# A change to a kernel

A Trainium2 kernel in raw Bass. Each change is traced through the code before it is run; then its result is given, and at the end why.

## The inputs

From the reference program:

~~~python
kernel_name = 'mk_seq_postln_d1_jaxref_r4_79ec0b'
_drawn_inputs = setup_inputs
def setup_inputs(seed: int=0):
    np.random.seed(seed)
    _w = jnp.asarray
    def _L0_attn_setup():
        import jax, jax.numpy as jnp
        import numpy as np
        H = 16
        DK = 128
        DV = 128
        M = 64
        EPS = 1e-05
        CLAMP = 32.0
        ROPE_BASE = 10000.0
        def _rope(x, cos, sin):
            x1, x2 = jnp.split(x, 2, axis=-1)
            return jnp.concatenate([x1 * cos - x2 * sin, x2 * cos + x1 * sin], axis=-1)
        key = jax.random.key(seed)
        ks = jax.random.split(key, 9)
        B, T, D = (1, 512, 512)
        sc = 0.02
        return {'hidden_states': jax.random.normal(ks[0], (B, T, D), jnp.float32), 'Wq': jax.random.normal(ks[1], (H * DK, D), jnp.float32) * sc, 'Wk': jax.random.normal(ks[2], (H * DK, D), jnp.float32) * sc, 'Wv': jax.random.normal(ks[3], (H * DV, D), jnp.float32) * sc, 'Wg': jax.random.normal(ks[4], (H * DV, D), jnp.float32) * sc, 'Wo': jax.random.normal(ks[5], (D, H * DV), jnp.float32) * sc, 'Ws1': jax.random.normal(ks[6], (16, D), jnp.float32) * sc, 'Ws2': jax.random.normal(ks[7], (H * M, 16), jnp.float32) * sc, 'bs2': jnp.zeros((H * M,), jnp.float32), 'g_norm_weight': jnp.ones((DV,), jnp.float32)}
    _L0_attn_in = _L0_attn_setup()
    def _L0_ffn_setup():
        import jax, jax.numpy as jnp
        import numpy as np
        key = jax.random.key(seed)
        k1, k2, k3, k4 = jax.random.split(key, 4)
        B, S, D_IN, D_OUT = (4, 1024, 512, 512)
        x = jax.random.normal(k1, (B, S, D_IN), dtype=jnp.float32)
        weight = jax.random.normal(k2, (D_OUT, D_IN), dtype=jnp.float32) * 0.02
        scale_weight = jax.random.uniform(k3, (D_OUT,), dtype=jnp.float32, minval=0.5, maxval=1.5)
        bias = jax.random.normal(k4, (D_OUT,), dtype=jnp.float32) * 0.02
        return {'x': x, 'weight': weight, 'scale_weight': scale_weight, 'bias': bias}
    _L0_ffn_in = _L0_ffn_setup()
    _d = {'L0_attn_hidden_states': _L0_attn_in['hidden_states'], 'L0_attn_Wq': _L0_attn_in['Wq'], 'L0_attn_Wk': _L0_attn_in['Wk'], 'L0_attn_Wv': _L0_attn_in['Wv'], 'L0_attn_Wg': _L0_attn_in['Wg'], 'L0_attn_Wo': _L0_attn_in['Wo'], 'L0_attn_Ws1': _L0_attn_in['Ws1'], 'L0_attn_Ws2': _L0_attn_in['Ws2'], 'L0_attn_bs2': _L0_attn_in['bs2'], 'L0_attn_g_norm_weight': _L0_attn_in['g_norm_weight'], 'L0_ffn_weight': _L0_ffn_in['weight'], 'L0_ffn_scale_weight': _L0_ffn_in['scale_weight'], 'L0_ffn_bias': _L0_ffn_in['bias']}
    _x0 = _d['L0_attn_hidden_states']
    _d['L0_attn_hidden_states'] = jax.random.normal(jax.random.fold_in(jax.random.key(seed), 1), (4, 512, 512), dtype=_x0.dtype)
    del _x0
    return _d
def setup_inputs(seed=0):
    import zlib
    import numpy as np
    out = dict(_drawn_inputs(seed))
    spreads = {'L0_attn_bs2': (0.0, 0.8), 'L0_attn_g_norm_weight': (1.0, 0.2)}
    factors = {'L0_attn_Wq': 8.0,
     'L0_attn_Wk': 8.0,
     'L0_attn_Ws1': 8.0,
     'L0_attn_Ws2': 8.0,
     'L0_ffn_bias': 3.39}
    for name, (base, spread) in spreads.items():
        noise = np.random.default_rng([zlib.crc32(name.encode()), seed]).standard_normal(out[name].shape)
        drawn = base * np.exp(spread * noise) if base else spread * noise
        out[name] = jnp.asarray(drawn.astype(out[name].dtype))
    for name, factor in factors.items():
        out[name] = (out[name] * factor).astype(out[name].dtype)
    return out
~~~

## The kernel

This version passes the check below. Parts that the changes do not touch are left out, as marked.

~~~python
from contextlib import ExitStack
import concourse.bass as bass
from concourse import mybir
P = 128
BATCH, T, D = 4, 512, 512
HEADS, DK, DV, M = 16, 128, 128, 64
RANK = 16
HG = 4
GROUPS = HEADS // HG
CB = T // P
CHUNKS = BATCH * CB
STEPS = GROUPS * CHUNKS
KT = D // P
F = HG * DK
H = HG * M
CLAMP, EPS = 32.0, 1e-5
SCALE = DK ** -0.5
WQ, WK, WV, WG, WO = range(5)
F32 = mybir.dt.float32
F32R = mybir.dt.float32r
ALU = mybir.AluOpType
ACT = mybir.ActivationFunctionType
AX = mybir.AxisListType
SMALL = {}
# ... lines 25 to 28 left out
SMALL_COLS = SMALL["ws2"][1]
def gated_slot_attention_block(nc, hs_cols, hs_rows, w_groups, ws1, small_in, ffn_w, ffn_scale, ffn_bias, out):
    with ExitStack() as ctx:
        def sb(name, cols, dt=F32):
            return ctx.enter_context(nc.sbuf_tensor(name, [P, cols], dt))
        def bank(name):
            return ctx.enter_context(nc.psum_tensor(name, [P, 512], F32))
        def sem(name):
            return ctx.enter_context(nc.semaphore(name))
        u_dram = nc.dram_tensor("u_scratch", (CHUNKS, P, P), F32, kind="Internal").ap()
        x_dram = nc.dram_tensor("x_scratch", (1 + CHUNKS + STEPS, P, D), F32, kind="Internal").ap()
# ... lines 40 to 53 left out
        masked, o_sq, qT, kT = [batch_raw[0][:, F * k:F * k + F] for k in range(4)]
        v = [batch_raw[1][:, F * k:F * k + F] for k in (0, 1)]
        gate = [batch_raw[1][:, F * k:F * k + F] for k in (2, 3)]
        prob, okT = ws1_raw[:, 0:H], ws1_raw[:, H:2 * H]
        s_clip, *es = [ws2_raw[:, H * k:H * k + H] for k in range(1, 4)]
        hs_raw = [sb(f"hs_raw{s}", KT * P) for s in range(2)]
        hs_hi = [sb(f"hs_hi{s}", KT * P, F32R) for s in range(2)]
        hs_lo = [sb(f"hs_lo{s}", KT * P, F32R) for s in range(2)]
        u_part = [sb(f"u_part{s}", P, F32R) for s in range(2)]
        rope_a, rope_b, q_rot = sb("rope_a", F), sb("rope_b", F), sb("q_rot", F)
        k_rot = [sb(f"k_rot{s}", F) for s in range(2)]
        es_hi = [sb(f"es_hi{s}", H, F32R) for s in range(2)]
        es_lo = [sb(f"es_lo{s}", H, F32R) for s in range(2)]
        esT = sb("esT", H)
        enzT = sb("enzT", H)
        cumsT = [sb(f"cumsT{s}", H) for s in range(2)]
        ok_max, p_sum, sum_sq = sb("ok_max", HG), sb("p_sum", HG), sb("sum_sq", HG)
        eps_sum, var, rms = sb("eps_sum", HG), sb("var", HG), sb("rms", HG)
        pT, states = sb("pT", H), sb("states", 2 * H)
        s1, s2 = states[:, 0:H], states[:, H:2 * H]
        o_gated = sb("o_gated", F)
        oT_hi, oT_lo = sb("oT_hi", F, F32R), sb("oT_lo", F, F32R)
        part = [sb(f"part{s}", D) for s in range(2)]
        bank_qv, bank_kg, bank_t, bank_a, bank_c, bank_e = [
            bank(n) for n in ("bank_qv", "bank_kg", "bank_t", "bank_a", "bank_c", "bank_e")]
        s1_acc, s2_acc = bank_c[:, 0:H], bank_c[:, H:2 * H]
        esT_acc, cumsT_acc = [bank_e[:, :].rearrange("p (r k t) -> p r k t", r=2, k=2)[:, :, k, :] for k in range(2)]
        bank_wo = ctx.enter_context(nc.psum_tensor("bank_wo", [P, 1024], F32))
        bank_s, bank_o = bank_wo[:, 0:512], bank_wo[:, 512:1024]
        slots_acc = okT_acc = bank_wo[:, H:2 * H]
        ok_acc = bank_wo[:, 512:512 + H]
        def w2_of(h):
            start = 512 * (h % 2) + P * (h // 2)
            return bank_wo[:, start:start + P]
        def o_of(h):
            start = 512 * (h % 2) + H + P * (h // 2)
            return bank_wo[:, start:start + P]
        def okT_of(h):
            rows, at = slice(64 * (h % 2), 64 * (h % 2) + 64), H + P * (h // 2)
            return bank_wo[rows, at:at + P]
        def paired(bank_half):
            return bank_wo[:, :].rearrange("p (e k r x) -> p e k r x", e=2, k=2, x=P)[:, :, bank_half, :, :]
        def by_parity(ap):
            return ap.rearrange("p (r e x) -> p e r x", e=2, x=P)
        LAST = 4
        bias_row = rope_b
        def quarters(t):
            return [t[:, D * s:D * s + D] for s in range(LAST)]
# ... lines 102 to 105 left out
        FIRST, SECOND = 0, 1
        STATS, MEAN_VAR, VAR_EPS, NEG_MEAN, RSTD, SHIFT, ROWS = range(7)
# ... lines 108 to 121 left out
        q_mm, k_mm, v_mm, g_mm, s_mm, out_mm = [sem(n) for n in ("q_mm", "k_mm", "v_mm", "g_mm", "s_mm", "out_mm")]
        a_mm, okT_mm, w2_mm, o_mm, states_mm, sumT_mm = [
            sem(n) for n in ("a_mm", "okT_mm", "w2_mm", "o_mm", "states_mm", "sumT_mm")]
        qT_mm, kT_mm, pT_mm, ok_mm, oT_mm = [sem(n) for n in ("qT_mm", "kT_mm", "pT_mm", "ok_mm", "oT_mm")]
        q_turned, q_summed, k_turned, k_summed = [sem(n) for n in ("q_turned", "q_summed", "k_turned", "k_summed")]
        qT_made, kT_made, v_made, states_made, a_masked, w2_masked = [
            sem(n) for n in ("qT_made", "kT_made", "v_made", "states_made", "a_masked", "w2_masked")]
        th_made, gate_made, s_clipped, es_made, es_hi_made, es_lo_made, esT_made, cumsT_made = [
            sem(n) for n in ("th_made", "gate_made", "s_clipped", "es_made", "es_hi_made", "es_lo_made",
                             "esT_made", "cumsT_made")]
        ok_scaled, ok_maxed, ok_shifted, prob_made, prob_summed, pT_made = [
            sem(n) for n in ("ok_scaled", "ok_maxed", "ok_shifted", "prob_made", "prob_summed", "pT_made")]
# ... lines 134 to 136 left out
        oT_hi_made, oT_lo_made, part_made = sem("oT_hi_made"), sem("oT_lo_made"), sem("part_made")
# ... lines 138 to 146 left out
        U_STORES = BATCH // 2
        LOOP_STORES = [U_STORES + STEPS // 2 + 1, U_STORES + STEPS // 2]
        def done(u, c, ahead=0):
            return u * CB + (c + 1 + ahead)
        def carried(u, c):
            return u * (CB - 1) + (c + 1)
        def all_steps_in_line(body):
            for u in range(GROUPS * BATCH):
                g, b = divmod(u, BATCH)
                last = b == BATCH - 1
                changes = last and g < GROUPS - 1
                for c in range(CB):
                    body(u, g, b, c, changes, CB if changes or not last else CB - 1 - c)
        SLOT = {WQ: 1, WK: 0, WV: 1, WG: 0, WO: 0}
        def raw_in(m, g, b=0):
            if m == WO:
                return g * 6 + b + 3
            if SLOT[m] == 0:
                return g * 6 + (1 if m == WK else 2)
            return g * 2 + (1 if m == WQ else 2)
        def next_raw_in(m, g):
            return g * 6 + (7 if m == WK else 8) if SLOT[m] == 0 else g * 2 + (3 if m == WQ else 4)
        FFN_RAW_IN = 2 * GROUPS + 1
        def per_head(ap, n=HG):
            return ap.rearrange("p (h x) -> p h x", h=n)
        def over_heads(ap, n=HG):
            return ap.unsqueeze(1).broadcast_to([P, n, ap.shape[1]])
        def over_columns(ap, n):
            return ap.unsqueeze(2).broadcast_to([P, ap.shape[1], n])
        def last_phase(eng, lag_max, tick, before=LAST, after={}):
            for t in range(LAST, before):
                tick(t, t % LAST)
                if t in after:
                    after[t]()
            with eng.Fori(before // LAST, CHUNKS // LAST) as r:
                for s in range(LAST):
                    tick(r * LAST + s, s)
            for t in range(CHUNKS, CHUNKS + lag_max):
                tick(t, t % LAST)
        def staged(t, s, lag):
            return t - lag, (s - lag) % LAST, not isinstance(t, int) or 0 <= t - lag < CHUNKS
# ... lines 188 to 190 left out
            def load_batch(b):
                sp.dma_start(batch_raw[b % 2][:, :].rearrange("p (c x) -> p c x", c=CB),
                             hs_cols[CB * b:CB * b + CB].rearrange("c p x -> p c x")).then_inc(batch_in[b % 2], 16)
            def store_u(b):
                sp.wait_ge(u_made, b + 1)
                sp.dma_start(u_dram[CB * b:CB * b + CB].rearrange("c p t -> p c t"),
                             part[b % 2][:, :].rearrange("p (c t) -> p c t", c=CB)).then_inc(stored[b % 2], 16)
            def load_hs(slot, chunk):
                sp.dma_start(hs_raw[slot][:, :], hs_cols[chunk]).then_inc(hs_in[slot], 16)
            def load_u(slot, chunk):
                sp.dma_start(u_part[slot][:, :].bitcast(F32), u_dram[chunk]).then_inc(u_in[slot], 16)
            def load_x(slot, row):
                sp.dma_start(part[slot][:, :], row).then_inc(part_in[slot], 16)
            def load_w(m, g):
                sp.dma_start(w_raw[SLOT[m]][:, :], w_groups[g, m]).then_inc(w_in[SLOT[m]], 16)
            def w_split(count):
                sp.wait_ge(w_hi_made, count)
                sp.wait_ge(w_lo_made, count)
# ... lines 209 to 234 left out
            def load_row(j, s):
                sp.dma_start(x_row[s], x_dram[j + (1 + STEPS)]).then_inc(x_in[s], 16)
            def row_free(j):
                sp.wait_ge(norm_sems[FIRST][ROWS], j + (1 - LAST))
# ... lines 239 to 292 left out
        def _(pool):
# ... lines 294 to 300 left out
            def hs_split(slot, n):
                pool.wait_ge(hs_hi_made, n)
                pool.tensor_tensor(hs_lo[slot][:, :], hs_raw[slot][:, :], hs_hi[slot][:, :].bitcast(F32),
                                   ALU.subtract).then_inc(hs_lo_made, 1)
            def q_sum(n):
                pool.wait_ge(q_turned, n)
                pool.tensor_tensor(q_rot[:, :], rope_a[:, :], rope_b[:, :], ALU.add).then_inc(q_summed, 1)
            def k_sum(slot, n):
                pool.wait_ge(k_turned, n)
                pool.tensor_tensor(k_rot[slot][:, :], rope_a[:, :], rope_b[:, :], ALU.add).then_inc(k_summed, 1)
            def es_split(slot, n):
                pool.wait_ge(es_hi_made, n)
                pool.tensor_tensor(es_lo[slot][:, :], es[slot][:, :], es_hi[slot][:, :].bitcast(F32),
                                   ALU.subtract).then_inc(es_lo_made, 1)
# ... lines 315 to 319 left out
            pool.wait_ge(zeroed, 3)
            def tick(t, s):
                j, slot, there = staged(t, s, 2)
                if there:
                    pool.wait_ge(norm_sems[FIRST][ROWS], j + 1)
                    pool.tensor_tensor(x1_bias[slot], x1[slot], bias_row[:, :], ALU.add).then_inc(biased_made, 1)
                for which, lag in ((FIRST, 0), (SECOND, 4)):
                    j, slot, there = staged(t, s, lag)
                    if there:
                        var_eps, rstd = norms[which][VAR_EPS][slot], norms[which][RSTD][slot]
                        pool.wait_ge(norm_sems[which][VAR_EPS], j + 1)
                        pool.tensor_tensor(rstd[:, :], var_eps[:, :], minus_half[:, 0:1], ALU.pow
                                           ).then_inc(norm_sems[which][RSTD], 1)
            def step(u, g, b, c, last, left):
                pool.wait_ge(o_gated_made, done(u, c))
                pool.wait_ge(var_made, done(u, c))
                pool.tensor_tensor(rms[:, :], var[:, :], minus_half[:, :], ALU.pow).then_inc(rms_made, 1)
                pool.wait_ge(rms_made, done(u, c))
                pool.tensor_tensor(per_head(o_gated[:, :]), per_head(o_gated[:, :]), over_columns(rms[:, :], DV),
                                   ALU.mult).then_inc(o_norm_made, 1)
                if left:
                    q_sum(done(u, c, 1))
# ... lines 342 to 358 left out
            pool.tensor_tensor(per_head(o_gated[:, :]), per_head(o_gated[:, :]), over_columns(rms[:, :], DV),
                               ALU.mult).then_inc(o_norm_made, 1)
            last_phase(pool, 4, tick)
        @block.scalar
        def _(act):
            def copy(dst, src, scale=1.0):
                return act.activation(dst, src, ACT.Copy, scale=scale)
            def split_u(b):
                u_bank = bank_a if b % 2 else bank_s
                act.wait_ge(u_mm, b + 1)
                if b >= 2:
                    act.wait_ge(stored[b % 2], 16 * (b // 2))
                if b:
                    act.wait_ge(u_made, b)
                copy(oT_hi[:, :], u_bank[:, :])
                copy(part[b % 2][0:RANK, :].bitcast(F32R), u_bank[0:RANK, :])
                copy(part[b % 2][64:64 + RANK, :].bitcast(F32R), u_bank[64:64 + RANK, :]).then_inc(u_hi_made, 1)
            def w_split(m, loads):
                act.wait_ge(w_in[SLOT[m]], 16 * loads)
                copy(w_hi[m][:, :], w_raw[SLOT[m]][:, :]).then_inc(w_hi_made, 1)
            def hs_split(slot, n_in):
                act.wait_ge(hs_in[slot], n_in)
                copy(hs_hi[slot][:, :], hs_raw[slot][:, :]).then_inc(hs_hi_made, 1)
            def exp_s(slot, n):
                act.wait_ge(s_clipped, n)
                act.activation(es[slot][:, :], s_clip[:, :], ACT.Exp).then_inc(es_made, 1)
                act.wait_ge(es_made, n)
                copy(es_hi[slot][:, :], es[slot][:, :]).then_inc(es_hi_made, 1)
            def from_bank(dst, src, wait, n, made):
                act.wait_ge(wait, n)
                copy(dst, src).then_inc(made, 1)
            def two(ap):
                return ap.rearrange("p (r t) -> p r t", r=2)
            def turned(slot, n, first):
                act.wait_ge(sumT_mm, n)
                copy(two(esT[:, :]), esT_acc).then_inc(esT_made, 1)
                if first:
                    copy(two(cumsT[slot][:, :]), cumsT_acc).then_inc(cumsT_made, 2)
                else:
                    for r in range(2):
                        act.activation(cumsT[slot][:, P * r:P * r + P], cumsT_acc[:, r, :], ACT.Identity,
                                       bias=cumsT[1 - slot][:, P * r + P - 1:P * r + P]).then_inc(cumsT_made, 1)
            act.wait_ge(ones_set, 2)
            hs_split(0, 16)
            split_u(0)
            w_split(WQ, raw_in(WQ, 0))
            split_u(1)
            act.wait_ge(const_in, 16)
            copy(ident_keep[:, 0:P], ident).then_inc(consts_made, 1)
            copy(ident_keep[:, P:2 * P], keep).then_inc(consts_made, 1)
            copy(ws2_part[0:64, :], ws2_raw[0:64, :]).then_inc(ws2_made, 1)
            copy(ws2_low[64:128, :], ws2_raw[64:128, :]).then_inc(ws2_made, 1)
            w_split(WK, raw_in(WK, 0))
            w_split(WV, raw_in(WV, 0))
# ... lines 413 to 419 left out
            from_bank(v[0][:, :], bank_qv[:, :], v_mm, 1, v_made)
            act.wait_ge(g_mm, 1)
            act.activation(gate[0][:, :], bank_kg[:, :], ACT.Tanh, scale=0.5).then_inc(th_made, 1)
            turned(0, 1, True)
            from_bank(kT[:, :], bank_t[:, :], kT_mm, 1, kT_made)
            def rows(which, j, slot, src, dst):
                neg_mean, rstd, shift = [norms[which][k][slot] for k in (NEG_MEAN, RSTD, SHIFT)]
                act.wait_ge(norm_sems[which][RSTD], j + 1)
                act.activation(shift[:, :], neg_mean[:, :], ACT.Copy, scale=rstd[:, 0:1]
                               ).then_inc(norm_sems[which][SHIFT], 1)
                act.wait_ge(norm_sems[which][SHIFT], j + 1)
                act.activation(dst, src, ACT.Identity, bias=shift[:, 0:1], scale=rstd[:, 0:1]
                               ).then_inc(norm_sems[which][ROWS], 1)
            def tick(t, s):
                j, slot, there = staged(t, s, 1)
                if there:
                    act.wait_ge(x1T_mm, j + 1)
                    copy(x1T_hi[slot], banks_T[slot][:, :]).then_inc(x1T_hi_made, 1)
                j, slot, there = staged(t, s, 0)
                if there:
                    rows(FIRST, j, slot, x_row[slot], x1[slot])
                j, slot, there = staged(t, s, 4)
                if there:
                    if not isinstance(j, int) or j >= LAST:
                        act.wait_ge(z_out[slot], (j - slot) * (16 // LAST))
                    rows(SECOND, j, slot, y_row[slot], z[slot])
                    act.wait_ge(norm_sems[SECOND][ROWS], j + 1)
                    act.dma_start(out[j], z[slot]).then_inc(z_out[slot], 16)
            def step(u, g, b, c, last, left):
# ... lines 449 to 454 left out
                act.wait_ge(ok_shifted, i)
                act.activation(prob, prob, ACT.Exp).then_inc(prob_made, 1)
                if last and c == 2:
                    act.wait_ge(q_mm, n)
# ... lines 459 to 467 left out
                if c == 0:
                    act.wait_ge(out_mm, i)
                    act.wait_ge(w_in[0], raw_in(WO, g, b) * 16)
                    copy(wo_hi[:, :], w_raw[0][:, :], gn).then_inc(wo_hi_made, 1)
                if left:
                    turned((c + 1) % 2, n, c == CB - 1)
                    if last and c == 2:
                        w_split(WV, next_raw_in(WV, g))
                    act.wait_ge(g_mm, n)
                    act.activation(gate[(c + 1) % 2][:, :], bank_kg[:, :], ACT.Tanh, scale=0.5).then_inc(th_made, 1)
                    from_bank(kT[:, :], bank_t[:, :], kT_mm, n, kT_made)
                if left == CB - 2:
                    act.wait_ge(wf_scaled_made, KT)
                    copy(wf_hi[:, :], w_raw[1][:, :]).then_inc(wf_hi_made, 1)
                if not left:
                    tick(1, 1)
                    tick(2, 2)
                act.wait_ge(o_mm, i)
                act.activation(by_parity(o_sq[:, :]), paired(1), ACT.Square).then_inc(o_squared, 1)
                if c < CB - 1:
                    from_bank(states[:, :], bank_c[:, :], states_mm, carried(u, c), states_made)
            all_steps_in_line(step)
            tick(3, 3)
            from_bank(oT_hi[:, :], bank_t[:, :], oT_mm, STEPS + 1, oT_hi_made)
            last_phase(act, 4, tick, before=2 * LAST)
        @block.vector
        def _(dve):
            def minus_hi(dst, src, hi):
                return dve.tensor_tensor(dst, src, hi.bitcast(F32), ALU.subtract)
            def split_u(b):
                dve.wait_ge(u_hi_made, b + 1)
                u_bank = bank_a if b % 2 else bank_s
                for q in (32, 96):
                    last = minus_hi(part[b % 2][q:q + RANK, :].bitcast(F32R), u_bank[q:q + RANK, :],
                                    oT_hi[q:q + RANK, :])
                last.then_inc(u_made, 1)
            def rotate(chunk, bank_in, turned, n):
                halves = "p (r x) -> p r x"
                x = bank_in[:, :].rearrange(halves, x=DK // 2)
                dve.tensor_tensor(rope_a[:, :].rearrange(halves, x=DK // 2), x,
                                  over_heads(cos_t[:, 64 * chunk:64 * chunk + 64], 2 * HG), ALU.mult)
                sins = sin_t[:, 128 * chunk:128 * chunk + 128]
                for half in range(2):
                    x = bank_in[:, :].rearrange("p (h e x) -> p h e x", e=2, x=DK // 2)[:, :, 1 - half, :]
                    y = rope_b[:, :].rearrange("p (h e x) -> p h e x", e=2, x=DK // 2)[:, :, half, :]
                    last = dve.tensor_tensor(y, x, over_heads(sins[:, 64 * half:64 * half + 64]), ALU.mult)
                last.then_inc(turned, 1)
            def rotate_q(chunk, n, first=False):
                dve.wait_ge(q_mm, n)
                if not first:
                    dve.wait_ge(k_summed, n - 1)
                rotate(chunk, bank_qv, q_turned, n)
            def rotate_k(chunk, n):
                dve.wait_ge(k_mm, n)
                dve.wait_ge(q_summed, n)
                rotate(chunk, bank_kg, k_turned, n)
            def w_split(m, n):
                dve.wait_ge(w_hi_made, n)
                minus_hi(w_lo[m][:, :], w_raw[SLOT[m]][:, :], w_hi[m][:, :]).then_inc(w_lo_made, 1)
            def lo(dst, src, hi, hi_made, n, made):
                dve.wait_ge(hi_made, n)
                minus_hi(dst, src, hi).then_inc(made, 1)
            def clip(n):
                dve.wait_ge(s_mm, n)
                dve.tensor_scalar(s_clip[:, :], slots_acc, CLAMP, -CLAMP, ALU.min, ALU.max).then_inc(s_clipped, 1)
            def make_gate(slot, n):
                dve.wait_ge(th_made, n)
                dve.scalar_tensor_tensor(gate[slot][:, :], gate[slot][:, :], 1.0, bank_kg[:, :], ALU.add, ALU.mult
                                         ).then_inc(gate_made, 1)
            def make_enz(slot, n):
                dve.wait_ge(cumsT_made, 2 * n)
                dve.reciprocal(enzT[:, :], cumsT[slot][:, :])
            def mask_a(n):
                dve.wait_ge(a_mm, n)
                dve.tensor_tensor(per_head(masked[:, :]), per_head(bank_a[:, :]), over_heads(keep), ALU.mult
                                  ).then_inc(a_masked, 1)
            def mask_w2(n):
                dve.wait_ge(w2_mm, n)
                dve.tensor_tensor(by_parity(masked[:, :]), paired(0),
                                  keep.unsqueeze(1).unsqueeze(1).broadcast_to([P, 2, 2, P]), ALU.mult
                                  ).then_inc(w2_masked, 1)
            split_u(0)
            w_split(WQ, 1)
# ... lines 551 to 566 left out
            def scale_ffn():
                dve.wait_ge(w_in[1], 16 * FFN_RAW_IN)
                dve.wait_ge(scale_in, 16)
                for k in range(KT):
                    cols = slice(D * k, D * k + D)
                    dve.tensor_tensor(w_raw[1][:, cols], w_raw[1][:, cols], scale_row[:, :], ALU.mult
                                      ).then_inc(wf_scaled_made, 1)
            def split_ffn():
                dve.wait_ge(wf_hi_made, 1)
                minus_hi(wf_lo[:, :], w_raw[1][:, :], wf_hi[:, :]).then_inc(wf_lo_made, 1)
            def stats(which, slot, row):
                dve.bn_stats(norms[which][STATS][slot][:, :], row).then_inc(norm_sems[which][STATS], 1)
            def mean_var(which, slot):
                dve.bn_aggr(norms[which][MEAN_VAR][slot][:, :], norms[which][STATS][slot][:, :]
                            ).then_inc(norm_sems[which][MEAN_VAR], 1)
            def norm_factors(which, j, slot):
                moments, var_eps, neg_mean = [norms[which][k][slot] for k in (MEAN_VAR, VAR_EPS, NEG_MEAN)]
                dve.wait_ge(norm_sems[which][MEAN_VAR], j + 1)
                dve.tensor_scalar(neg_mean[:, :], moments[:, 0:1], -1.0, None, ALU.mult)
                dve.tensor_scalar(var_eps[:, :], moments[:, 1:2], EPS, None, ALU.add
                                  ).then_inc(norm_sems[which][VAR_EPS], 1)
            def tick(t, s):
                first, second, middle = [staged(t, s, lag) for lag in (0, 4, 2)]
                if first[2]:
                    j, slot, _ = first
                    dve.wait_ge(x_in[slot], (j - slot) * (16 // LAST) + 16)
                    stats(FIRST, slot, x_row[slot])
                if second[2]:
                    j, slot, _ = second
                    dve.wait_ge(ffn_mm, j + 1)
                    dve.wait_ge(biased_made, j + 1)
                    dve.tensor_tensor(y_row[slot], banks_ffn[slot][:, :], x1_bias[slot], ALU.add).then_inc(y_made, 1)
                    dve.wait_ge(y_made, j + 1)
                    stats(SECOND, slot, y_row[slot])
                if first[2]:
                    dve.wait_ge(norm_sems[FIRST][STATS], first[0] + 1)
                if second[2]:
                    dve.wait_ge(norm_sems[SECOND][STATS], second[0] + 1)
                if middle[2]:
                    j, slot, _ = middle
                    lo(x1T_lo[slot], banks_T[slot][:, :], x1T_hi[slot], x1T_hi_made, j + 1, x1T_lo_made)
                for which, (j, slot, there) in ((FIRST, first), (SECOND, second)):
                    if there:
                        mean_var(which, slot)
                for which, (j, slot, there) in ((FIRST, first), (SECOND, second)):
                    if there:
                        norm_factors(which, j, slot)
            def step(u, g, b, c, last, left):
# ... lines 615 to 619 left out
                dve.wait_ge(okT_mm, i)
                dve.scalar_tensor_tensor(okT, okT_acc, SCALE, enzT[:, :], ALU.mult, ALU.mult).then_inc(ok_scaled, 1)
                lo(oT_lo[:, :], bank_t[:, :], oT_hi[:, :], oT_hi_made, i, oT_lo_made)
                dve.wait_ge(ok_mm, i)
                dve.tensor_reduce(ok_max[:, :], per_head(ok_acc), AX.X, ALU.max).then_inc(ok_maxed, 1)
                dve.wait_ge(ok_maxed, i)
                dve.tensor_tensor(per_head(prob), per_head(ok_acc), over_columns(ok_max[:, :], M), ALU.subtract
                                  ).then_inc(ok_shifted, 1)
                if left:
                    rotate_k((c + 1) % CB, n)
                    clip(n)
                dve.wait_ge(prob_made, i)
                dve.tensor_reduce(p_sum[:, :], per_head(prob), AX.X, ALU.add).then_inc(prob_summed, 1)
                dve.wait_ge(pT_mm, i)
                dve.tensor_tensor(pT[:, :], bank_t[:, 0:H], enzT[:, :], ALU.mult).then_inc(pT_made, 1)
                dve.wait_ge(prob_summed, i)
                dve.scalar_tensor_tensor(eps_sum[:, :], p_sum[:, :], 4 * EPS, p_sum[:, :], ALU.mult, ALU.mult
                                         ).then_inc(eps_scaled, 1)
                if last and c == 2:
                    w_split(WQ, g * 4 + 5)
                if last and c == 3:
                    w_split(WG, g * 4 + 8)
                if not left:
                    tick(1, 1)
                dve.wait_ge(out_mm, i)
                dve.wait_ge(part_in[c % 2], (u * (CB // 2) + (c // 2 + 1)) * 16)
                dve.tensor_tensor(part[c % 2][:, :], bank_a[:, :], part[c % 2][:, :], ALU.add).then_inc(part_made, 1)
                if not left:
                    tick(2, 2)
                mask_w2(i)
                if not left:
                    tick(3, 3)
                if last and c == 2:
                    w_split(WK, g * 4 + 6)
                if left:
                    make_enz((c + 1) % 2, n)
                    make_gate((c + 1) % 2, n)
                dve.wait_ge(o_squared, i)
                dve.wait_ge(oT_mm, i)
                dve.tensor_tensor(by_parity(o_gated[:, :]), paired(1), by_parity(gate[c % 2]), ALU.mult
                                  ).then_inc(o_gated_made, 1)
                dve.tensor_reduce(sum_sq[:, :], per_head(o_sq[:, :]), AX.X, ALU.add).then_inc(sq_summed, 1)
                dve.wait_ge(sq_summed, i)
                dve.wait_ge(eps_scaled, i)
                dve.scalar_tensor_tensor(var[:, :], sum_sq[:, :], 4.0 / DV, eps_sum[:, :], ALU.mult, ALU.add
                                         ).then_inc(var_made, 1)
                if left:
                    mask_a(n)
                if c == 0:
                    dve.wait_ge(wo_hi_made, u + 1)
                    dve.scalar_tensor_tensor(wo_lo[:, :], w_raw[0][:, :], gn, wo_hi[:, :].bitcast(F32),
                                             ALU.mult, ALU.subtract).then_inc(wo_lo_made, 1)
                if last and c == 2:
                    w_split(WV, g * 4 + 7)
# ... lines 674 to 678 left out
            def last_oT():
                lo(oT_lo[:, :], bank_t[:, :], oT_hi[:, :], oT_hi_made, STEPS + 1, oT_lo_made)
            def last_part():
                dve.wait_ge(out_mm, STEPS + 1)
                dve.wait_ge(part_in[0], (STEPS // 2 + 1) * 16)
                dve.tensor_tensor(part[0][:, :], bank_o[:, :], part[0][:, :], ALU.add).then_inc(part_made, 1)
            last_oT()
            last_phase(dve, 4, tick, before=2 * LAST, after={LAST: last_part})
        @block.tensor
        def _(pe):
            def product(dst, lhs, rhs, start=True, stop=True, **kw):
                for n, (x, y) in enumerate(((lhs[0], rhs[0]), (lhs[0], rhs[1]), (lhs[1], rhs[0]))):
                    mm = pe.matmul(dst, x, y, start=start and n == 0, stop=stop and n == 2, **kw)
                return mm
            def cols(pair, a, n):
                return tuple(t[:, a:a + n] for t in pair)
            def project(m, dst, slot):
                for k in range(KT):
                    mm = product(dst[:, :], cols((hs_hi[slot], hs_lo[slot]), P * k, P),
                                 cols((w_hi[m], w_lo[m]), F * k, F), start=k == 0, stop=k == KT - 1)
                return mm
            def transposes(src, n=HG):
                for h in range(n):
                    mm = pe.transpose(bank_t[:, P * h:P * h + P], src[:, P * h:P * h + P], ident)
                return mm
            def w_ready(n):
                pe.wait_ge(w_hi_made, n)
                pe.wait_ge(w_lo_made, n)
            def turn_and_sum(slot, n):
                pe.wait_ge(es_hi_made, n)
                pe.wait_ge(es_lo_made, n)
                for r in range(2):
                    for x, half in enumerate((es_hi, es_lo)):
                        mm = pe.matmul(bank_e[:, 2 * P * r:2 * P * r + 2 * P], half[slot][:, P * r:P * r + P],
                                       ident_keep[:, :], start=x == 0, stop=x == 1)
                mm.then_inc(sumT_mm, 1)
            def scores(n):
                pe.wait_ge(kT_made, n)
                for h in range(HG):
                    mm = pe.matmul(bank_a[:, P * h:P * h + P], kT[:, P * h:P * h + P], qT[:, P * h:P * h + P],
                                   start=True, stop=True)
                mm.then_inc(a_mm, 1)
            def low_rank(b):
                pe.wait_ge(batch_in[b % 2], 16 * (b // 2 + 1))
                if b >= 2:
                    pe.wait_ge(u_made, b - 1)
                for k in range(KT):
                    mm = pe.matmul(per_head((bank_a if b % 2 else bank_s)[:, :], CB), ws1_raw[:, P * k:P * k + P],
                                   batch_raw[b % 2][:, :].rearrange("p (c k t) -> p c k t", c=CB, k=KT)[:, :, k, :],
                                   start=k == 0, stop=k == KT - 1)
                mm.then_inc(u_mm, 1)
# ... lines 730 to 734 left out
            w_ready(1)
            project(WQ, bank_qv, 0).then_inc(q_mm, 1)
            low_rank(2)
            w_ready(2)
            project(WK, bank_kg, 0).then_inc(k_mm, 1)
            low_rank(3)
            pe.wait_ge(const_in, 16)
# ... lines 742 to 744 left out
            w_ready(3)
            project(WV, bank_qv, 0).then_inc(v_mm, 1)
            pe.wait_ge(u_in[0], 16)
            pe.wait_ge(ws2_made, 3)
            pe.wait_ge(u_made, BATCH)
            pe.matmul(slots_acc, u_part[0][:, :], ws2_part[:, 0:H], start=True, stop=True).then_inc(s_mm, 1)
            w_ready(4)
            pe.wait_ge(k_turned, 1)
            project(WG, bank_kg, 0).then_inc(g_mm, 1)
            turn_and_sum(0, 1)
            pe.wait_ge(qT_made, 1)
            pe.wait_ge(k_summed, 1)
            transposes(k_rot[0]).then_inc(kT_mm, 1)
            scores(1)
            def tick(t, s):
                j, slot, there = staged(t, s, 2)
                if there:
                    pe.wait_ge(x1T_lo_made, j + 1)
                    for k in range(KT):
                        mm = product(banks_ffn[slot][:, :], cols((x1T_hi[slot], x1T_lo[slot]), P * k, P),
                                     cols((wf_hi, wf_lo), D * k, D), start=k == 0, stop=k == KT - 1)
                    mm.then_inc(ffn_mm, 1)
                j, slot, there = staged(t, s, 0)
                if there:
                    pe.wait_ge(norm_sems[FIRST][ROWS], j + 1)
                    for k in range(KT):
                        mm = pe.transpose(banks_T[slot][:, P * k:P * k + P], x1[slot][:, P * k:P * k + P], ident)
                    mm.then_inc(x1T_mm, 1)
            def step(u, g, b, c, last, left):
# ... lines 774 to 776 left out
                if left:
# ... lines 778 to 780 left out
                    if last and c == CB - 1:
                        w_ready(g * 4 + 5)
                    project(WQ, bank_qv, nxt).then_inc(q_mm, 1)
                pe.wait_ge(a_masked, i)
                if c:
                    pe.wait_ge(states_made, carried(u, c - 1))
                for h in range(HG):
                    head = slice(P * h, P * h + P)
# ... lines 789 to 801 left out
                if left:
                    pe.wait_ge(gate_made, i)
                    if last and c == CB - 1:
                        w_ready(g * 4 + 6)
                    project(WK, bank_kg, nxt).then_inc(k_mm, 1)
                    pe.wait_ge(q_summed, n)
                    pe.wait_ge(oT_lo_made, i)
                    transposes(q_rot).then_inc(qT_mm, 1)
                pe.wait_ge(ok_scaled, i)
                for r in range(2):
                    mm = pe.transpose(ok_acc[:, P * r:P * r + P], okT[:, P * r:P * r + P], ident)
                mm.then_inc(ok_mm, 1)
                if left:
                    pe.wait_ge(u_in[nxt], (u * 2 + ((c + 1) // 2 + 1)) * 16)
                    pe.matmul(slots_acc, u_part[nxt][:, :], ws2_cols(g, last and c == CB - 1), start=True,
                              stop=True).then_inc(s_mm, 1)
                    pe.wait_ge(q_turned, n)
                    if last and c == CB - 1:
                        w_ready(g * 4 + 7)
                    project(WV, bank_qv, nxt).then_inc(v_mm, 1)
                pe.wait_ge(prob_made, i)
                if left:
                    pe.wait_ge(qT_made, n)
                else:
                    pe.wait_ge(oT_lo_made, i)
                transposes(prob, HG // 2).then_inc(pT_mm, 1)
                if c == 1:
                    pe.wait_ge(wo_hi_made, u + 1)
                    pe.wait_ge(wo_lo_made, u + 1)
                for h in range(HG):
                    mm = product(bank_a[:, :], cols((oT_hi, oT_lo), P * h, P), cols((wo_hi, wo_lo), D * h, D),
                                 start=h == 0, stop=h == HG - 1)
                mm.then_inc(out_mm, 1)
                pe.wait_ge(pT_made, i)
                pe.wait_ge(esT_made, i)
                if left:
                    pe.wait_ge(s_clipped, n)
                for h in range(HG):
                    rows, at = slice(64 * (h % 2), 64 * (h % 2) + 64), slice(P * (h // 2), P * (h // 2) + P)
                    mm = pe.matmul(w2_of(h), esT[rows, at], pT[rows, at], start=True, stop=True)
                if c:
                    for h in range(HG):
                        rows, at = slice(64 * (h % 2), 64 * (h % 2) + 64), slice(P * (h // 2), P * (h // 2) + P)
                        mm = pe.matmul(o_of(h), pT[rows, at], s2[rows, at], start=False, stop=False,
                                       skip_group_check=True)
                mm.then_inc(w2_mm, 1)
                if left:
                    pe.wait_ge(cumsT_made, 2 * i)
                    turn_and_sum(nxt, n)
                    pe.wait_ge(k_turned, n)
                    if last and c == CB - 1:
                        w_ready(g * 4 + 8)
                    project(WG, bank_kg, nxt).then_inc(g_mm, 1)
                    pe.wait_ge(k_summed, n)
                    transposes(k_rot[nxt]).then_inc(kT_mm, 1)
                if not left:
                    tick(1, 1)
                    pe.wait_ge(part_made, i)
                    tick(2, 2)
                pe.wait_ge(w2_masked, i)
                for h in range(HG):
                    head = slice(P * h, P * h + P)
                    mm = pe.matmul(o_of(h), masked[:, head], v[now][:, head], start=False, stop=True,
                                   skip_group_check=True)
                mm.then_inc(o_mm, 1)
                if c < CB - 1:
                    for h in range(HG):
                        pe.matmul(s1_acc[:, M * h:M * h + M], k_rot[now][:, P * h:P * h + P],
                                  es[now][:, M * h:M * h + M], start=c == 0 and h == 0, stop=True,
                                  skip_group_check=True)
                    for h in range(HG):
                        rows, at = slice(64 * (h % 2), 64 * (h % 2) + 64), slice(DV * (h // 2), DV * (h // 2) + DV)
                        mm = pe.matmul(s2_acc[rows, at], es[now][:, M * h:M * h + M], v[now][:, DV * h:DV * h + DV],
                                       start=False, stop=True, skip_group_check=True)
                    mm.then_inc(states_mm, 1)
                if left:
                    pe.wait_ge(part_made, i)
                    scores(n)
            def ws2_cols(g, next_group):
                g = g + 1 if next_group else g
                return ws2_part[:, bass.ds(g * H, H)]
            all_steps_in_line(step)
            pe.wait_ge(o_gated_made, STEPS + 1)
            tick(3, 3)
            pe.wait_ge(o_norm_made, STEPS + 1)
            transposes(o_gated).then_inc(oT_mm, 1)
            def last_out():
                pe.wait_ge(oT_lo_made, STEPS + 1)
                for h in range(HG):
                    mm = product(bank_o[:, :], cols((oT_hi, oT_lo), P * h, P), cols((wo_hi, wo_lo), D * h, D),
                                 start=h == 0, stop=h == HG - 1)
                mm.then_inc(out_mm, 1)
            last_out()
            last_phase(pe, 2, tick)
def kernel(**inputs):
# ... lines 897 to 899 left out
    def arr(name):
        return np.ascontiguousarray(inputs[name])
    hs = arr("L0_attn_hidden_states").reshape(CHUNKS, P, D)
    hs_cols = hs.reshape(CHUNKS, P, KT, P).transpose(0, 3, 2, 1).reshape(CHUNKS, P, KT * P)
    def grouped(w):
        return w.reshape(GROUPS, F, KT, P).transpose(0, 3, 2, 1).reshape(GROUPS, P, KT * F)
# ... lines 906 to 918 left out
    at = np.arange(P)
# ... lines 920 to 940 left out
    args = [nc.dram_tensor(n, a.shape, mybir.dt.from_np(a.dtype), kind="ExternalInput").ap() for n, a in arrays.items()]
    out = nc.dram_tensor("out", (CHUNKS, P, D), F32, kind="ExternalOutput").ap()
# ... lines 943 to 946 left out
~~~

## The check

Each version is built for the chip and then run in the instruction-level simulator with its race detector on. The run must end, and the outputs must be finite and agree with the reference within bounds. A version can fail by a data race, a semaphore race, a deadlock, NaN or inf, wrong values, a read of memory that it has not written, or a refusal by the build. The simulator fills memory that was never written with NaN and refuses most reads of bytes that still belong to an earlier tile. The race detector takes semaphore waits and drains, with what follows from them, as order. Queue order serves between TensorE's matmuls and transposes, except in the row-tile case below; on another engine it does not order a compute instruction's write after an earlier compute instruction's read, whatever the distance. It also counts as data races, when nothing orders them, two engines on one PSUM bank and 32-partition quadrant, reads included; two matmuls from different row tiles of one tiling mode into one bank and quadrant; and two Pool instructions in which different Q7 cores both read or both write the same 16 partitions, the cores being counted from each operand's start partition. A wait on an engine's compute instruction covers its earlier compute instructions. Most reads of SBUF or PSUM bytes last written under another tensor's name are refused, padding included.

## Change 1, to the kernel above

~~~diff
--- before.py
+++ after.py
@@ -64,7 +64,7 @@
         k_rot = [sb(f"k_rot{s}", F) for s in range(2)]
         es_hi = [sb(f"es_hi{s}", H, F32R) for s in range(2)]
         es_lo = [sb(f"es_lo{s}", H, F32R) for s in range(2)]
-        esT = sb("esT", H)
+        esT = [sb(f"esT{s}", H) for s in range(2)]
         enzT = sb("enzT", H)
         cumsT = [sb(f"cumsT{s}", H) for s in range(2)]
         ok_max, p_sum, sum_sq = sb("ok_max", HG), sb("p_sum", HG), sb("sum_sq", HG)
@@ -391,7 +391,7 @@
                 return ap.rearrange("p (r t) -> p r t", r=2)
             def turned(slot, n, first):
                 act.wait_ge(sumT_mm, n)
-                copy(two(esT[:, :]), esT_acc).then_inc(esT_made, 1)
+                copy(two(esT[slot][:, :]), esT_acc).then_inc(esT_made, 1)
                 if first:
                     copy(two(cumsT[slot][:, :]), cumsT_acc).then_inc(cumsT_made, 2)
                 else:
@@ -482,10 +482,10 @@
                 if not left:
                     tick(1, 1)
                     tick(2, 2)
+                if c < CB - 1:
+                    from_bank(states[:, :], bank_c[:, :], states_mm, carried(u, c), states_made)
                 act.wait_ge(o_mm, i)
                 act.activation(by_parity(o_sq[:, :]), paired(1), ACT.Square).then_inc(o_squared, 1)
-                if c < CB - 1:
-                    from_bank(states[:, :], bank_c[:, :], states_mm, carried(u, c), states_made)
             all_steps_in_line(step)
             tick(3, 3)
             from_bank(oT_hi[:, :], bank_t[:, :], oT_mm, STEPS + 1, oT_hi_made)
@@ -630,8 +630,6 @@
                     clip(n)
                 dve.wait_ge(prob_made, i)
                 dve.tensor_reduce(p_sum[:, :], per_head(prob), AX.X, ALU.add).then_inc(prob_summed, 1)
-                dve.wait_ge(pT_mm, i)
-                dve.tensor_tensor(pT[:, :], bank_t[:, 0:H], enzT[:, :], ALU.mult).then_inc(pT_made, 1)
                 dve.wait_ge(prob_summed, i)
                 dve.scalar_tensor_tensor(eps_sum[:, :], p_sum[:, :], 4 * EPS, p_sum[:, :], ALU.mult, ALU.mult
                                          ).then_inc(eps_scaled, 1)
@@ -644,7 +642,12 @@
                 dve.wait_ge(out_mm, i)
                 dve.wait_ge(part_in[c % 2], (u * (CB // 2) + (c // 2 + 1)) * 16)
                 dve.tensor_tensor(part[c % 2][:, :], bank_a[:, :], part[c % 2][:, :], ALU.add).then_inc(part_made, 1)
-                if not left:
+                dve.wait_ge(pT_mm, i)
+                dve.tensor_tensor(pT[:, :], bank_t[:, 0:H], enzT[:, :], ALU.mult).then_inc(pT_made, 1)
+                if left:
+                    dve.wait_ge(pT_made, i)
+                    make_enz((c + 1) % 2, n)
+                else:
                     tick(2, 2)
                 mask_w2(i)
                 if not left:
@@ -652,7 +655,6 @@
                 if last and c == 2:
                     w_split(WK, g * 4 + 6)
                 if left:
-                    make_enz((c + 1) % 2, n)
                     make_gate((c + 1) % 2, n)
                 dve.wait_ge(o_squared, i)
                 dve.wait_ge(oT_mm, i)
@@ -819,12 +821,6 @@
                     if last and c == CB - 1:
                         w_ready(g * 4 + 7)
                     project(WV, bank_qv, nxt).then_inc(v_mm, 1)
-                pe.wait_ge(prob_made, i)
-                if left:
-                    pe.wait_ge(qT_made, n)
-                else:
-                    pe.wait_ge(oT_lo_made, i)
-                transposes(prob, HG // 2).then_inc(pT_mm, 1)
                 if c == 1:
                     pe.wait_ge(wo_hi_made, u + 1)
                     pe.wait_ge(wo_lo_made, u + 1)
@@ -832,13 +828,28 @@
                     mm = product(bank_a[:, :], cols((oT_hi, oT_lo), P * h, P), cols((wo_hi, wo_lo), D * h, D),
                                  start=h == 0, stop=h == HG - 1)
                 mm.then_inc(out_mm, 1)
+                pe.wait_ge(prob_made, i)
+                if left:
+                    pe.wait_ge(qT_made, n)
+                else:
+                    pe.wait_ge(oT_lo_made, i)
+                transposes(prob, HG // 2).then_inc(pT_mm, 1)
+                if left:
+                    pe.wait_ge(cumsT_made, 2 * i)
+                    turn_and_sum(nxt, n)
+                    pe.wait_ge(k_turned, n)
+                    if last and c == CB - 1:
+                        w_ready(g * 4 + 8)
+                    project(WG, bank_kg, nxt).then_inc(g_mm, 1)
+                if not left:
+                    tick(1, 1)
                 pe.wait_ge(pT_made, i)
                 pe.wait_ge(esT_made, i)
                 if left:
                     pe.wait_ge(s_clipped, n)
                 for h in range(HG):
                     rows, at = slice(64 * (h % 2), 64 * (h % 2) + 64), slice(P * (h // 2), P * (h // 2) + P)
-                    mm = pe.matmul(w2_of(h), esT[rows, at], pT[rows, at], start=True, stop=True)
+                    mm = pe.matmul(w2_of(h), esT[now][rows, at], pT[rows, at], start=True, stop=True)
                 if c:
                     for h in range(HG):
                         rows, at = slice(64 * (h % 2), 64 * (h % 2) + 64), slice(P * (h // 2), P * (h // 2) + P)
@@ -846,24 +857,8 @@
                                        skip_group_check=True)
                 mm.then_inc(w2_mm, 1)
                 if left:
-                    pe.wait_ge(cumsT_made, 2 * i)
-                    turn_and_sum(nxt, n)
-                    pe.wait_ge(k_turned, n)
-                    if last and c == CB - 1:
-                        w_ready(g * 4 + 8)
-                    project(WG, bank_kg, nxt).then_inc(g_mm, 1)
                     pe.wait_ge(k_summed, n)
                     transposes(k_rot[nxt]).then_inc(kT_mm, 1)
-                if not left:
-                    tick(1, 1)
-                    pe.wait_ge(part_made, i)
-                    tick(2, 2)
-                pe.wait_ge(w2_masked, i)
-                for h in range(HG):
-                    head = slice(P * h, P * h + P)
-                    mm = pe.matmul(o_of(h), masked[:, head], v[now][:, head], start=False, stop=True,
-                                   skip_group_check=True)
-                mm.then_inc(o_mm, 1)
                 if c < CB - 1:
                     for h in range(HG):
                         pe.matmul(s1_acc[:, M * h:M * h + M], k_rot[now][:, P * h:P * h + P],
@@ -874,6 +869,15 @@
                         mm = pe.matmul(s2_acc[rows, at], es[now][:, M * h:M * h + M], v[now][:, DV * h:DV * h + DV],
                                        start=False, stop=True, skip_group_check=True)
                     mm.then_inc(states_mm, 1)
+                if not left:
+                    pe.wait_ge(part_made, i)
+                    tick(2, 2)
+                pe.wait_ge(w2_masked, i)
+                for h in range(HG):
+                    head = slice(P * h, P * h + P)
+                    mm = pe.matmul(o_of(h), masked[:, head], v[now][:, head], start=False, stop=True,
+                                   skip_group_check=True)
+                mm.then_inc(o_mm, 1)
                 if left:
                     pe.wait_ge(part_made, i)
                     scores(n)
~~~

### Trace

1. Hunks in order.
 - `esT` becomes two tensors of H columns (+1 KiB per partition).
 - `turned` writes `esT[slot]`.
 - ACT copies `states` from bank_c before the `o_mm` wait and Square.
 - DVE makes pT after the `part` add, then waits `pT_made` and runs `make_enz` before `mask_w2`.
 - PE moves the prob transposes, with their waits, to after the `out_mm` products; `turn_and_sum`, project WG and `tick(1, 1)` go before w2; the state matmuls go before the o matmuls.

2. esT slots. At i=1, `turned(1, 2)` writes `esT[1]` while w2 reads `esT[now]`, slot 0, filled by the prologue `turned(0, 1, True)`. At i=2 the write goes to slot 0, last read by w2 of i=1. ACT waits `sumT_mm` 3, and that matmul follows the old w2 on PE. Closed by `act.wait_ge(sumT_mm, n)`.

3. enzT. Could the new reciprocal overwrite enzT while pT or okT still reads it? `dve.wait_ge(pT_made, i)` stands between, and it covers the earlier okT read. `cumsT_made` 2n needs `sumT_mm` n, which PE issues before its own `pT_made` wait, so no cycle arises. Closed.

4. States order. For c=0..2, s2 is read by the o_of(pT, s2) matmuls before `w2_mm`, and `states_mm` comes later on PE. ACT's overwrite waits `states_mm`, so those reads are covered. ACT then waits `o_mm`, and PE reaches it without `states_made` of that step. Closed.

5. PSUM with left nonzero. bank_t: the prob transposes wait `qT_made` n, and the kT transposes follow `pT_made`. bank_kg: project WG waits `k_turned`. bank_e: rewritten only after `cumsT_made` 2i. bank_a: scores waits `part_made`. bank_wo: w2 still waits `s_clipped`. No printed pair is left open here.

6. Progress, left nonzero. DVE waits `out_mm` and then `pT_mm`; PE raises both in that order, the second needing `prob_made`, which ACT raises after `ok_shifted`, earlier on DVE. For c=0 ACT waits `out_mm` before `turned`; PE supplies it earlier. No cycle shows.

7. Who guards oT_lo for the out products? They read `cols((oT_hi, oT_lo), P * h, P)`. DVE writes oT_lo in `lo(oT_lo[:, :], bank_t[:, :], oT_hi[:, :], oT_hi_made, i, oT_lo_made)`. With left nonzero PE has `pe.wait_ge(oT_lo_made, i)` before `transposes(q_rot)`, ahead of the products. That case closes.

8. The last step: u=15, c=3, changes false, left = 4-1-3 = 0, i = 15*4+4 = 64. The block holding `transposes(q_rot)` and its wait is skipped, and so is the WV block. The wait on `oT_lo_made` 64 existed only in the `else` beside the prob transposes. It used to precede the products; after the change it follows them.

9. Does another wait cover it? Before the products PE waits `ok_scaled` 64. On DVE the okT instruction that raises `ok_scaled` is issued before the `lo` instruction, so its completion says nothing of the later write. The ok transposes then run; `c == 1` is false; no other wait is printed between `ok_scaled` and the products. `prob_made` 64, which would follow `ok_shifted` and hence the `lo` write, now also comes after the products. So PE reads oT_lo while DVE may still be writing it. The Trainium skill's overview says engines run in parallel and order only through semaphores. Lines 774 to 776 and 789 to 801 are left out; no such wait is assumed there.

10. Would that race stop progress? No: the products need no further event, and the later waits are all raised. The wrong operand would be step 63's oT_lo, a small low-order part, so values might hardly move, yet the access pair is unordered.

11. The tail ticks. PE `tick(1, 1)` waits FIRST ROWS 2, from ACT's tick(1), fed by Pool and by DVE's tick(1) ahead of its `out_mm` wait. DVE's tick(2) needs `x1T_hi_made` 1, from ACT's tick(1). No cycle. Which bank `banks_T[1]` names is left out, so its relation to the pT read of bank_t, now later than that tick's issue, stays undecided and carries no weight.

12. Forecast: the first 63 steps hold on the printed lines. In step 64 the out products read oT_lo against DVE's unordered write, a missing order on every schedule. A data race is the expected failure; no deadlock or build refusal was found ahead of it.

Verdict before the run: it fails with a data race (chance of passing: 5 in 100).

### Result

The version failed with a data race.

~~~text
RaceCondition: Single-core race (core 0)
READ(oT_hi) without proper synchronization with prior op WRITE(oT_hi) which is Activation instruction #913, but this READ is only synchronized with Activation instructions through #912.
Prior Instruction I-3448 : ACT Activation wait:S[oT_mm]>=64 out=[dt.float32r@oT_hi_set:[[512, 128], [1, 512]]] in=[dt.float32@bank_t_set:[[512, 128], [1, 512]], 0, 1, 0] func=ActivationFunctionType.Copy  update:S[oT_hi_made]++1
Current Instruction I-15496 :  PE Matmult out=[dt.float32@bank_a_set:[[512, 128], [1, 512]]] in=[dt.float32r@wo_hi_set:[[2048, 128], [1, 512]], dt.float32r@oT_hi_set:[[512, 128], [1, 128]]] start_tensor_calc=True stop_tensor_calc=False tile_size=(128, 128) tile_position=(0, 0) 
~~~

## Trying a fix

Steps 8 and 9 found this missing wait. I-3448, the ACT copy behind `oT_mm` 64, writes oT_hi; I-15496 is the out product that reads it into bank_a. The same late `oT_lo_made` 64 also ordered oT_hi, because `lo` waits `oT_hi_made` 64 first.

~~~diff
--- before.py
+++ after.py
@@ -825,4 +825,6 @@
                     pe.wait_ge(wo_hi_made, u + 1)
                     pe.wait_ge(wo_lo_made, u + 1)
+                if not left:
+                    pe.wait_ge(oT_lo_made, i)
                 for h in range(HG):
                     mm = product(bank_a[:, :], cols((oT_hi, oT_lo), P * h, P), cols((wo_hi, wo_lo), D * h, D),
@@ -832,6 +834,4 @@
                 if left:
                     pe.wait_ge(qT_made, n)
-                else:
-                    pe.wait_ge(oT_lo_made, i)
                 transposes(prob, HG // 2).then_inc(pT_mm, 1)
                 if left:
~~~

The wait now precedes both the out products and the prob transposes, so it orders oT_hi, oT_lo and the bank_t read. DVE's `lo` and ACT's copy need nothing from those products, so no cycle arises, and no count changes. The remaining risk is PE's earlier `tick(1, 1)`: `banks_T[1]` is defined on left-out lines. It is likely not bank_t, which still holds the transposed prob, so a pass is expected. Chance of passing: 88 in 100.

The patched version passed the check.

The pass confirms that PE at step 64 lacked only this order; it was not run on a chip. The patch cures the fault and keeps every move of the change. The wait stands under `if not left:`, so other steps gain nothing; dropping the `else` copy was not tested alone. The forecast's "likely not bank_t" guessed at left-out lines: the pass shows no race there, but not which bank it is.

## Why change 1 failed

The deciding rule is the check's: semaphore waits, and what follows from them, give order. Before the change, the `else` wait on `oT_lo_made` and the wait on `prob_made` both stood ahead of the `out_mm` products at the last step, and either covered the operands. The Trainium skill's overview says engines run in parallel and synchronize only through semaphores, so a chip could read stale oT_hi too (not run).

The trace in hindsight. The forecast was right. Steps 8 and 9 decided it: at step 64 the wait now comes after the products, and that is the real cause. They named oT_lo, while the message names oT_hi; the same wait guards both, and the patched version has neither race.

Step 10 is false in "The wrong operand would be step 63's oT_lo": oT_hi is unordered as well, so the main operand could be stale. Step 4 is false in "For c=0..2, s2 is read": those matmuls stand under `if c:`, so at c=0 they do not run.

Step 9 rested partly on left-out lines 774 to 776 and 789 to 801; the result settles that they hold no wait that orders the oT_hi write. Which bank `banks_T[1]` names in step 11 is still not printed, but the patched version keeps that tick in the same place and passed the check, so no race was found there.

To carry over. When instructions are moved ahead of a block whose waits also protected them, check each branch, above all the last trip where an `if left` block is skipped, for a wait that still orders, directly or through other waits, everything they read and write.
